# A change to a kernel

A Trainium2 kernel in raw Bass. Each change is traced through the code before it is run; then its result is given, and at the end why.

## The inputs

From the reference program:

~~~python
kernel_name = 'mk_xattn_ffn_d4_seqx_r4_4eba3b'
~~~

The reference program's inputs, by name, type and shape:

~~~text
x: float32 [4, 1024, 256]
ctx_1024: float32 [4, 77, 256]
mask_BxS2_if0: int32 [4, 77]
mask_BxS2_ik0: int32 [4, 77]
L0_xattn_Wq: float32 [256, 256]
L0_xattn_Wk: float32 [128, 256]
L0_xattn_Wv: float32 [256, 256]
L0_xattn_Wo: float32 [256, 256]
L0_xattn_lambda_q1: float32 [128]
L0_xattn_lambda_k1: float32 [128]
L0_xattn_lambda_q2: float32 [128]
L0_xattn_lambda_k2: float32 [128]
L0_ffn_ln1_g: float32 [256]
L0_ffn_ln1_b: float32 [256]
L0_ffn_ln2_g: float32 [256]
L0_ffn_ln2_b: float32 [256]
L0_ffn_Wq: float32 [256, 256]
L0_ffn_bq: float32 [256]
L0_ffn_Wk: float32 [256, 256]
L0_ffn_bk: float32 [256]
L0_ffn_Wv: float32 [256, 256]
L0_ffn_bv: float32 [256]
L0_ffn_Wp: float32 [256, 256]
L0_ffn_bp: float32 [256]
L0_ffn_gate_W: float32 [256, 8]
L0_ffn_gate_b: float32 [8]
L0_ffn_exp_W1: float32 [8, 256, 1024]
L0_ffn_exp_b1: float32 [8, 1024]
L0_ffn_exp_W2: float32 [8, 1024, 256]
L0_ffn_exp_b2: float32 [8, 256]
L1_xattn_Wq: float32 [256, 256]
L1_xattn_Wk: float32 [256, 256]
L1_xattn_Wv: float32 [256, 256]
L1_xattn_Wo: float32 [256, 256]
L1_xattn_bo: float32 [256]
L1_ffn_W1: float32 [1024, 256]
L1_ffn_b1: float32 [1024]
L1_ffn_W2: float32 [256, 1024]
L1_ffn_b2: float32 [256]
L2_xattn_Wq: float32 [256, 256]
L2_xattn_bq: float32 [256]
L2_xattn_Wk: float32 [256, 256]
L2_xattn_bk: float32 [256]
L2_xattn_Wv: float32 [256, 256]
L2_xattn_bv: float32 [256]
L2_xattn_Wo: float32 [256, 256]
L2_xattn_bo: float32 [256]
L2_ffn_W_exp: float32 [256, 1024]
L2_ffn_b_exp: float32 [1024]
L2_ffn_up_weights: float32 [10, 512, 2, 2]
L2_ffn_up_bias: float32 [1024]
L2_ffn_down_weights: float32 [10, 512, 2, 2]
L2_ffn_W_con: float32 [1024, 256]
L2_ffn_b_con: float32 [256]
L2_ffn_down_bias: float32 [256]
L3_xattn_q_w: float32 [256, 256]
L3_xattn_q_b: float32 [256]
L3_xattn_k_w: float32 [256, 256]
L3_xattn_k_b: float32 [256]
L3_xattn_v_w: float32 [256, 256]
L3_xattn_v_b: float32 [256]
L3_ffn_Wq: float32 [256, 1024]
L3_ffn_bq: float32 [1024]
L3_ffn_Wk: float32 [256, 1024]
L3_ffn_bk: float32 [1024]
L3_ffn_Wv: float32 [256, 1024]
L3_ffn_bv: float32 [1024]
L3_ffn_Wr: float32 [256, 16]
L3_ffn_br: float32 [16]
L3_ffn_Wo: float32 [256, 256]
L3_ffn_bo: float32 [256]
~~~

## The kernel

This version passes the check below. Parts that the changes do not touch are left out, as marked.

~~~python
from contextlib import ExitStack
import concourse.bass as bass
from concourse import mybir
import numpy as np
P = 128
NB, T, D, TC = 4, 1024, 256, 77
NT = T // P
KD = D // P
CH = 512
HID = 4 * D
NM = HID // P
NE = 8
NH, DH = 16, 16
NG, GH = 4, 4
# ... lines 15 to 20 left out
WS = 64.0
BIG = 60000.0
MAGIC = 1.5 * 2.0 ** 23
QB = 127.0
MROW = 96
NP = 5
TCH = CH // P
# ... lines 28 to 33 left out
F32, F16, I32, U32 = mybir.dt.float32, mybir.dt.float16, mybir.dt.int32, mybir.dt.uint32
# ... lines 35 to 45 left out
FLAT_N, PAD_N = KD * D, GH * D
# ... lines 47 to 51 left out
        self.phase, self.batch = 0, 0
    def full(self, key, batch=None):
# ... lines 54 to 56 left out
        key = self.full(key)
        if (name, key) in self.value:
# ... lines 59 to 61 left out
    def at(self, name, key, batch=None):
# ... lines 63 to 70 left out
        for kt in range(NT):
# ... lines 72 to 145 left out
        for kt in range(NT):
# ... lines 147 to 160 left out
def build(nc, A, out, known, stages):
    led = Ledger(known)
    with ExitStack() as ctx:
        def sb(name, shape, dt):
            return ctx.enter_context(nc.sbuf_tensor(name, shape, dt))
        def dram(name, shape, dt):
            return nc.dram_tensor(name, shape, dt, kind="Internal").ap()
# ... lines 168 to 171 left out
        Wexp = sb("butterflied_W_exp", [P, KD, HID], F32)
        RT = sb("butterflied_W_con_turned", [P, NM, D], F32)
        X = sb("x_tokens", [P, NT, D], F32)
        H = sb("h_tokens", [P, NT, D], F32)
        XT = sb("x_channels_hi_lo", [P, 2, KD, T], F16)
        QS = sb("q_stack", [P, 2, GH, T], F16)
        KS = sb("k_stack", [P, 2, GH, T], F16)
        KX = sb("k_stack_context", [MROW + 2, len(XL), NH, TX], F16)
# ... lines 180 to 192 left out
        BC = sb("bias_columns", [P, NBC], F32)
# ... lines 194 to 198 left out
        epsc = sb("eps_zero_minus_magic", [P, 3], F32)
# ... lines 200 to 279 left out
        XTm = XT[:, :, :, :].rearrange("p s k c -> p (s k c)")[:, 0:2 * 2 * KD * TILE].rearrange("p (n s k c) -> p n s k c", n=2, s=2, k=KD)
# ... lines 281 to 286 stand in the diff
        cts = ksf[:, 640:640 + NB * KD * TC].bitcast(F16).rearrange("p (s b k c) -> p s b k c", s=2, b=NB, k=KD)
# ... lines 288 to 300 left out
        XNc = [area(32 * c + 28, TCH * D).rearrange("p (t d) -> p t d", d=D) for c in range(2)]
        hb = [area(32 * c, 2 * HID).rearrange("p (n c) -> p n c", n=2) for c in range(2)]
        hr = [area(32 * c + 8, 2 * HID).rearrange("p (n c) -> p n c", n=2) for c in range(2)]
        hq = [area(32 * c + 16, 2 * HID, F16).rearrange("p (n c) -> p n c", n=2) for c in range(2)]
        hqT = [area(32 * c + 20, 2 * HID, F16).rearrange("p (n c) -> p n c", n=2) for c in range(2)]
        xq = [area(32 * c + 24, TCH * D, F16).rearrange("p (t d) -> p t d", d=D) for c in range(2)]
# ... lines 307 to 311 left out
        Wsel = area(18, 3 * 2 * KD * D, F16).rearrange("p (w s k d) -> p w s k d", w=3, s=2, k=KD)
# ... lines 313 to 334 left out
        d_ctxw = dram("scr_ctx_weights", [P, len(CTXW), 2 * FLAT_N], F16)
        d_kx = dram("scr_k_context", [NB + 1, 2, len(XL) * KD, P, TC], F16)
        d_vx = dram("scr_v_context", [NB + 1, TC, len(XL), D], F32)
        d_mask = dram("scr_mask", [NB + 1, NH, TC], F16)
        d_q = dram("scr_q", [2, KD * P, T], F16)
        d_k = dram("scr_k", [2, KD * P, T], F16)
# ... lines 341 to 349 stand in the diff
        sems = {n: ctx.enter_context(nc.semaphore("s_" + n)) for n in names}
# ... lines 351 to 357 left out
        def did(name, *key):
            inc = 16 if name[:3] in ("ld_", "st_") else 1
            return sems[name], led.mark(name, key, inc)
        def of(name, *key, batch=None):
            return sems[name], led.at(name, key, batch)
# ... lines 363 to 400 left out
        def tokens(c, t=None):
            return slice(c * CH, (c + 1) * CH) if t is None else slice(c * CH + t * P, c * CH + (t + 1) * P)
# ... lines 403 to 408 left out
        def _(sp):
# ... lines 410 to 455 left out
            def load_keys(kx, vx, mask):
                for n, s in enumerate((0, 1, 0)):
                    sp.dma_start(KX[16 * n:16 * n + 16, :, :, 0:TC].rearrange("i l h c -> i (l h) c"),
                                 kx[s].rearrange("n p c -> (n p) c").rearrange("(h i) c -> i h c", i=DH)).then_inc(*did("ld_kx", "k", n))
# ... lines 460 to 474 stand in the diff
                n = NT if L == "F3" else GH * NT
                for s in range(2):
                    r = slice(MROW + s, MROW + s + 1)
# ... lines 478 to 484 stand in the diff
                w = n * T // P
# ... lines 486 to 489 left out
            def spill_half(L, n, dst, src, m):
                sp.wait_ge(*of("dve", L, n + "lo", m))
                sp.dma_start(dst[:, m * P:(m + 1) * P].rearrange("s p c -> p s c"), src[:, :, m]).then_inc(*did(f"st_{n}{m}", L))
# ... lines 493 to 497 left out
            def chain_step(kind, L, c, *i):
                if kind == "Q":
                    m, = i
                    sp.wait_ge(*of("dve", L, "qlo", c, m))
                    sp.dma_start(d_q[:, m * P:(m + 1) * P, tokens(c)].rearrange("s p c -> p s c"), qhlc[c][:, :, m]).then_inc(*did(f"st_qc{m}{c}", L))
                elif kind == "LD":
                    m, = i
                    sp.wait_ge(*of(f"st_qc{m}{c}", L))
                    for n, s in enumerate((0, 0, 1)):
                        sp.dma_start(chunk_stack[m][16 * n:16 * n + 16, c],
                                     d_q[s, m * P:(m + 1) * P, tokens(c)].rearrange("(h i) c -> i h c", i=DH)).then_inc(*did(f"ld_qc{m}{c}", L, n))
# ... lines 509 to 514 left out
            def own_attention(L):
                spill(L, 0)
                stacks(L, True, 0)
                spill_half(L, "q", d_q, qhl, 1)
                spill_half(L, "k", d_k, khl, 1)
# ... lines 520 to 536 stand in the diff
                            sp.wait_ge(*of("pe", "B0", "ST", NG - 1, NT - 1, GH - 1, batch=b - 1))
                        if i:
# ... lines 539 to 543 left out
                    sp.dma_start(d_moe[2 * b + 1, w], w_split[:, w].rearrange("p s c -> p (s c)")).then_inc(*did(f"st_wexp{w}", 1))
                sp.dma_start(QS[48:MROW, :, :, :], A["c_qs"]).then_inc(*did("ld_const", 1))
# ... lines 546 to 551 stand in the diff
                    sp.dma_start(KVW[:, 2:].rearrange("p w s k d -> p w (s k d)"), d_ctxw[:, 2:]).then_inc(*did("ld_kvw"))
                    sp.dma_start(maskr, A["mask"][0:NB].unsqueeze(0)).then_inc(*did("ld_kvw", "mask"))
                    for n in range(NB):
                        sp.dma_start(ct4[:, n], A["ctxT"][n:n + 1].rearrange("o (k p) c -> p (o k) c", p=P)).then_inc(*did("ld_kvw", "context", n))
                if b + 1 < NB:
                    sp.wait_ge(*of("pe", "B0", "PV", NG - 1, NT - 1, 1))
# ... lines 558 to 598 left out
                sp.dma_start(b1t[i % 4], A["exp_b1"][bass.ds(e, 1)].rearrange("o p m -> p (o m)")).then_inc(*did(f"ld_b1{i % 4}", i))
# ... lines 600 to 605 stand in the diff
            for i in range(NTILE):
# ... lines 607 to 609 left out
                if i == 2:
                    sp.wait_ge(*of("ld_const", 0))
# ... lines 612 to 617 left out
            with sp.Fori(0, NB) as b:
                bs = bass.ds(b, 1)
                sp.dma_start(QS[48:MROW, :, :, :], A["c_qs"]).then_inc(*did("ld_const", 1))
                sp.dma_start(KS[48:MROW, :, :, :], A["c_qs"]).then_inc(*did("ld_const", 3))
# ... lines 622 to 655 left out
        def _(pe):
            holder, turn = {}, {"A": 0, "S": 0, "SB": 0}
            def claim(kind, *key):
                name = kind
                if kind in turn:
                    ring = ("S0", "S1", "B0", "B1") if kind == "SB" else (kind + "0", kind + "1")
                    name = ring[turn[kind] % len(ring)]
                    turn[kind] += 1
                led.slot[led.full(key)] = name
                if name in holder:
                    reader = led.known.freed[holder[name]] if known else None
                    pe.wait_ge(sems[reader[0] if known else "act"], led.known.value[reader] if known else 1)
                holder[name] = led.full(key)
                return SLOT[name]
# ... lines 670 to 672 left out
            def split3(o, left, right, first, last, **kw):
                pe.matmul(o, left[0], right[0], start=first, stop=False, **kw)
                pe.matmul(o, left[0], right[1], start=False, stop=False, **kw)
                return pe.matmul(o, left[1], right[0], start=False, stop=last, **kw)
# ... lines 677 to 680 left out
            def parts(t, *i):
                return t[(slice(None), 0) + i], t[(slice(None), 1) + i]
# ... lines 683 to 708 left out
            for k in range(KD):
                for m in range(NM):
                    mm = pe.transpose(flat[:, 2 * HID + k * HID + m * P:2 * HID + k * HID + (m + 1) * P], rows_e[:, m, k * P:(k + 1) * P], identf[:])
            mm.then_inc(once["pe"], 1)
            batch_end(pe, "pe")
            def busy(s, n):
                for _ in range(n):
                    pe.matmul(s[:, 0:CH], ident[:], Wq1[:, 0, 0:CH], start=True, stop=True)
# ... lines 717 to 729 stand in the diff
                        mm = split3(s[:, c * CH:(c + 1) * CH], weight(k), parts(XT, k, slice(c * CH, (c + 1) * CH)), k == 0, k == KD - 1)
                mm.then_inc(*did("pe", *key))
            def wflat(name, m):
                return lambda k: (Wf[:, wi[name], 0, k, m * P:(m + 1) * P], Wf[:, wi[name], 1, k, m * P:(m + 1) * P])
            def context_key(name, k, a, b):
                return KVW[:, ci[name], 0, k, a:b], KVW[:, ci[name], 1, k, a:b]
            def expert_places(b):
                now, led.batch = led.batch, b
                s = claim("S", "RT", "places")
                pe.wait_ge(*of("dve", "RT", "chosen"))
                pe.matmul(s[:, 0:NT * NE], before_p, chosen, start=True, stop=True)
                pe.matmul(s[:, NT * NE:2 * NT * NE], onesf[:], chosen, start=True, stop=True).then_inc(*did("pe", "RT", "places"))
# ... lines 742 to 758 left out
            def output_last(L, g, on, w):
                pe.wait_ge(*of("dve", L, "onlo", g))
                for t in range(NT):
                    mm = split3(banks[t // 2][:, (t % 2) * D:(t % 2 + 1) * D], parts(on, g, slice(t * P, (t + 1) * P)),
                                (w[0:on.shape[0], 0, g, :], w[0:on.shape[0], 1, g, :]), False, True, skip_group_check=True)
                    if t % 2:
# ... lines 765 to 771 stand in the diff
                    for k in range(KD):
                        split3(s[:, 0:D], parts(XT, k, slice(t * P, (t + 1) * P)),
# ... lines 774 to 776 left out
                ring = {s[1:]: n % NP for n, s in enumerate(s for s in steps if s[0] == "ST")}
                for step in steps:
# ... lines 779 to 809 stand in the diff
                            if a >= (c + 1) * CH:
# ... lines 811 to 817 stand in the diff
                    elif kind == "PV":
# ... lines 819 to 823 left out
                        if c == 0 or kt >= NT // 2:
                            pe.wait_ge(*of("act", L, "exp", g, kt, GH - 1))
# ... lines 826 to 846 left out
            def difference_attention():
# ... lines 848 to 852 left out
                for k in range(KD):
                    mm = split3(s[:, 0:TC], context_key("A0k", k, 0, P), parts(CT, k, slice(0, TC)), k == 0, k == KD - 1)
                mm.then_inc(*did("pe", "K0"))
                s = claim("S", "V0")
                for k in range(KD):
# ... lines 858 to 881 stand in the diff
                    mm.then_inc(*did("pe", "A", "O", m))
                for t in range(NT):
# ... lines 884 to 892 stand in the diff
                    mm.then_inc(*did("pe", "A", "W", t))
# ... lines 894 to 909 left out
            def chain_step(kind, N, c, *i):
# ... lines 911 to 979 left out
                elif kind == "W":
# ... lines 981 to 983 left out
                    pe.wait_ge(*of("dve", L, "olo", c))
                    for n in range(2):
                        o = s[:, n * D:(n + 1) * D]
                        for k in range(KD):
                            split3(o, parts(XT, k, tokens(c, 2 * p + n)), (Wf[:, wi[L + "o"], 0, k, :], Wf[:, wi[L + "o"], 1, k, :]), k == 0, False)
                        mm = bias_rows(o, L + "o", P)
                    mm.then_inc(*did("pe", L, "W", c, p))
                elif kind == "XQ":
                    s = claim("SB", "L1", "XQ", c)
# ... lines 993 to 999 stand in the diff
                elif kind == "H1":
                    t, = i
                    s = claim("A", "L1", "H1", c, t)
                    busy(s, 1)
# ... lines 1004 to 1105 left out
            led.phase, led.batch = 2, 0
            with pe.Fori(0, NB):
# ... lines 1108 to 1125 stand in the diff
                    for k in range(KD):
                        split3(s[:, 0:D], parts(XT, k, slice(t * P, (t + 1) * P)), (Wsel[:, 2, 0, k, :], Wsel[:, 2, 1, k, :]), k == 0, False)
                    pe.matmul(s[:, 0:D], ident[0:1, 0:1].to_broadcast([1, P]), bvh[:, 0, :], start=False, stop=False)
                    pe.matmul(s[:, 0:D], ident[0:1, 0:1].to_broadcast([1, P]), bvh[:, 1, :], start=False, stop=True).then_inc(*did("pe", "F3", "v", t))
                pe.wait_ge(*of("ld_const", 4))
                for step in last_attention_steps():
                    kind = step[0]
                    h = step[1] if len(step) > 1 else None
                    if kind == "S":
# ... lines 1135 to 1138 left out
                        pe.matmul(s[:], QS[:, 0, h, t * P:(t + 1) * P], KS[:, 0, h, c * CH:(c + 1) * CH], start=True, stop=False)
# ... lines 1140 to 1153 stand in the diff
                            mm = pe.matmul(s[:, c * CH:(c + 1) * CH], KS[0:MROW + 2, 1, h, kt * P:(kt + 1) * P],
                                           QS[0:MROW + 2, 1, h, c * CH:(c + 1) * CH], start=False, stop=True)
                        mm.then_inc(*did("pe", "F3", "ST", h, kt))
# ... lines 1157 to 1178 left out
        def _(act):
# ... lines 1180 to 1209 left out
            def x_affine(N, g_, b_):
                for c in range(2):
# ... lines 1212 to 1214 left out
                    for k in range(KD):
                        act.activation(tmp[:, k * CH:(k + 1) * CH], slot("T", N, c)[:, k * CH:(k + 1) * CH], ACT.Identity,
                                       bias=BC[:, bc[b_] + k:bc[b_] + k + 1], scale=BC[:, bc[g_] + k:bc[g_] + k + 1]
                                       ).then_inc(*(frees("act", "T", N, c) if k else did("act", N, "x0", c)))
            def q_k_f32(L):
                before = None
                for m in range(KD):
                    for n in ("q", "k"):
# ... lines 1223 to 1226 left out
                        act.activation(tmp, slot(L, n, m), ACT.Identity, bias=BC[:, bc[L + n] + m:bc[L + n] + m + 1],
                                       scale=(0.25 if n == "q" else 1.0) / WS).then_inc(*frees("act", L, n, m))
# ... lines 1229 to 1263 left out
            def own_attention(L):
                q_k_f32(L)
                act.wait_ge(*of("dve", L, "ones"))
                for t in range(NT):
                    act.wait_ge(*of("pe", L, "v", t))
                    act.activation(VP[:, t, :, 0:DH], slot(L, "v", t)[:, 0:D].rearrange("p (h d) -> p h d", d=DH), ACT.Copy,
                                   scale=1.0 / WS).then_inc(*did("act", L, "vp", t))
                    released((L, "v", t), "act", (L, "vp", t))
                exps(L, own_attention_steps(led.batch > 0))
            def context_keys():
                act.wait_ge(*of("ld_kvw", "context", NB - 1))
                act.activation(cts[:, 0], ct4, ACT.Copy).then_inc(*did("act", "cts_hi"))
                for n in range(NB):
                    for l, L in enumerate(XL):
                        for m in range(KD):
# ... lines 1279 to 1282 left out
                            act.activation(kxf[:, n % 2, l * KD + m], slot("KX", n, l, m)[:, 0:TC], ACT.Identity, bias=b_,
                                           scale=1.0 / WS).then_inc(*frees("act", "KX", n, l, m))
# ... lines 1285 to 1288 left out
            def chain_step(kind, N, c, *i):
                L = N
                if kind == "LN":
                    act.wait_ge(*of("dve", N, "mv", c))
                    act.activation(sd[:, TCH * c:TCH * (c + 1)], mv[:, TCH * c:TCH * (c + 1), 1], ACT.Sqrt, bias=epsc[:, 0:1],
                                   scale=1.0).then_inc(*did("act", N, "sd", c))
# ... lines 1295 to 1298 left out
                elif kind == "T":
                    act.wait_ge(*of("pe", "T", N, c))
                    act.activation(XT[:, 0, :, tokens(c)], both(slot("T", N, c)), ACT.Copy).then_inc(*did("act", N, "xhi", c))
                elif kind == "Q":
# ... lines 1303 to 1305 left out
                    act.activation(tmpc[c][:, m], slot(L, "q", c, m), ACT.Identity, bias=b_, scale=0.25 / WS).then_inc(*frees("act", L, "q", c, m))
                elif kind == "ST":
                    g, jp = i
                    n = 2 * g + jp
                    act.wait_ge(*of("pe", L, "ST", c, g, jp))
# ... lines 1311 to 1320 left out
                elif kind == "BK":
# ... lines 1322 to 1327 stand in the diff
                elif kind == "QZ":
                    t, = i
                    act.wait_ge(*of("dve", "L1", "h", c, t))
# ... lines 1331 to 1337 stand in the diff
                elif kind == "HQ":
# ... lines 1339 to 1342 left out
                    act.activation(hqT[c][:, t % 2], slot("L1", "HQ", c, t).bitcast(F16)[:, 0:HID], ACT.Copy).then_inc(*did("act", "L1", "hqT", c, t))
                    released(("L1", "HQ", c, t), "act", ("L1", "hqT", c, t))
                elif kind == "G":
                    m, = i
                    act.wait_ge(*of("pe", "L2", "G", c, m))
                    act.activation(gT[c][:, m], slot("L2", "G", c, m)[:, 0:CH], ACT.Gelu, bias=upb[:, m:m + 1], scale=1.0).then_inc(*did("act", "L2", "g", c, m))
                    released(("L2", "G", c, m), "act", ("L2", "g", c, m))
            def difference_attention():
# ... lines 1351 to 1354 left out
                act.activation(KP0[:, 0, 0:TC], slot("K0")[:, 0:TC], ACT.Copy, scale=1.0 / WS).then_inc(*did("act", "kp0hi"))
                act.wait_ge(*of("pe", "V0"))
                act.activation(VP0[0:TC, 0, :], slot("V0")[0:TC, 0:D], ACT.Copy, scale=1.0 / WS).then_inc(*did("act", "vp0hi"))
# ... lines 1358 to 1364 left out
                for t in range(NT):
# ... lines 1366 to 1368 left out
                    for h in range(2):
                        act.activation(E0[:, t % 2, h], slot("A", "S", t)[:, h * TC:(h + 1) * TC], ACT.Exp, bias=sm[:, 2 * t + h:2 * t + h + 1],
                                       scale=1.0, accum_out=sm[:, 16 + 2 * t + h:17 + 2 * t + h]
# ... lines 1372 to 1385 left out
            def experts():
                def rows_affine(i):
# ... lines 1388 to 1390 left out
                    for k in range(KD):
                        act.activation(turned[:, i % 2, k], slot("T", i)[:, k * TILE:(k + 1) * TILE], ACT.Identity,
                                       bias=BC[:, bc["ln2_b"] + k:bc["ln2_b"] + k + 1], scale=BC[:, bc["ln2_g"] + k:bc["ln2_g"] + k + 1]
                                       ).then_inc(*(frees("act", "T", i) if k else did("act", "x0", i)))
                rows_affine(0)
                for i in range(NTILE):
                    for m in range(NM):
# ... lines 1398 to 1403 left out
                        act.activation(midf[:, n % 3], slot("U", i, m)[:, 0:TILE], ACT.Gelu, bias=b1t[i % 4][:, m:m + 1],
                                       scale=1.0 / WS).then_inc(*frees("act", "U", i, m))
# ... lines 1406 to 1425 left out
            with act.Fori(0, NB):
# ... lines 1427 to 1440 left out
                for m in range(KD):
                    for w, n in enumerate("qk"):
# ... lines 1443 to 1446 left out
                        act.activation(tmp, slot("F3", n, m), ACT.Identity, bias=bsel[:, 2 * m + w:2 * m + w + 1],
                                       scale=gcol[:, 4 + 2 * m + w:5 + 2 * m + w]).then_inc(*frees("act", "F3", n, m))
# ... lines 1449 to 1528 left out
        def _(dve):
# ... lines 1530 to 1628 left out
            def step(*key):
                return did("dve", *key)
# ... lines 1631 to 1688 left out
                    dve.scalar_tensor_tensor(q0[:, 1, h], slot("A", "Q", h), float(P) ** -0.5 / WS, q0[:, 0, h], ALU.mult,
                                             ALU.subtract).then_inc(*step("A", "qlo", h))
# ... lines 1691 to 1696 left out
                        dve.tensor_reduce(sm[:, 2 * t:2 * t + 2], slot("A", "S", t)[:, 0:2 * TC].rearrange("p (h c) -> p h c", h=2), AX, ALU.max,
                                          negate=True).then_inc(*step("A", "m", t))
# ... lines 1699 to 1703 left out
                        dve.tensor_tensor(sm[:, 48 + u:49 + u], sm[:, 33 + 2 * u:34 + 2 * u], lamt[:, 5:6], ALU.mult).then_inc(*step("A", "r1", u))
                        dve.wait_ge(*of("dve", "A", "r1", u))
                        dve.tensor_scalar(A0[:, u], E0[:, u % 2, 1], sm[:, 48 + u:49 + u], None, ALU.mult).then_inc(*step("A", "p1", u))
# ... lines 1707 to 1710 left out
                dve.tensor_tensor(AT0[0:TC, 1], slot("A", "PT")[0:TC], AT0[0:TC, 0], ALU.subtract).then_inc(*step("A", "ptlo"))
# ... lines 1712 to 1714 left out
                    dve.tensor_tensor(AO0[:, 1, m], slot("A", "O", m), AO0[:, 0, m], ALU.subtract).then_inc(*step("A", "olo", m))
# ... lines 1716 to 1719 left out
                dve.tensor_scalar(sm[:, 128:136], sm[:, 120:128], (1.0 - LAM0) / WS, None, ALU.mult).then_inc(*step("A", "rw"))
# ... lines 1721 to 1725 left out
                    dve.scalar_tensor_tensor(X[:, t], slot("A", "W", t)[:, 0:D], sm[:, 128 + t:129 + t], H[:, t], ALU.mult,
                                             ALU.add).then_inc(*step("A", "x", t))
# ... lines 1728 to 1735 left out
                    dve.tensor_reduce(mpart[:, j * NT + t, c:c + 1], slot(L, "S", g, t, j, c)[:, 0:n], AX,
                                      ALU.max).then_inc(*frees("dve", L, "S", g, t, j, c))
# ... lines 1738 to 1746 left out
                dve.tensor_copy(mrow[0:n, g % 2, 0], slot(L, "MT", g)[0:n, 0:P]).then_inc(*step(L, "mhi", g))
                dve.wait_ge(*of("dve", L, "mhi", g))
                dve.tensor_tensor(mrow[0:n, g % 2, 1], slot(L, "MT", g)[0:n, 0:P], mrow[0:n, g % 2, 0], ALU.subtract).then_inc(*step(L, "mrow", g))
# ... lines 1750 to 1792 left out
            def chunk_stats(N, c, t):
                dve.bn_stats(stats[:, TCH * c + t], X[:, TCH * c + t]).then_inc(*step(N, "bn", c, t))
            def ternary_input(c):
                a = slice(TCH * c, TCH * (c + 1))
                dve.wait_ge(*of("dve", "L1", "xn", c, TCH - 1))
                dve.tensor_reduce(sm[:, 0:8][:, a], XNc[c], AX, ALU.max, apply_absolute_value=True).then_inc(*step("L1", "amax", c))
                dve.wait_ge(*of("dve", "L1", "amax", c))
                dve.tensor_scalar(sm[:, 0:8][:, a], sm[:, 0:8][:, a], EPS, None, ALU.max).then_inc(*step("L1", "xs", c))
# ... lines 1801 to 1803 left out
                dve.tensor_scalar(sm[:, 16:24][:, a], sm[:, 8:16][:, a], QB, None, ALU.mult).then_inc(*step("L1", "xm", c))
                dve.tensor_scalar(sm[:, 24:32][:, a], sm[:, 0:8][:, a], wsc[:, 2:3], None, ALU.mult).then_inc(*step("L1", "xsc", c))
                dve.wait_ge(*of("dve", "L1", "xsc", c))
# ... lines 1807 to 1818 stand in the diff
                dve.wait_ge(*of("act", "L1", "gelu", c, t))
                dve.tensor_reduce(sm[:, a:a + 1], hb[c][:, t % 2], AX, ALU.max, apply_absolute_value=True).then_inc(*step("L1", "ha", c, t))
                dve.wait_ge(*of("dve", "L1", "ha", c, t))
                dve.tensor_scalar(sm[:, a:a + 1], sm[:, a:a + 1], EPS, None, ALU.max).then_inc(*step("L1", "hs", c, t))
                dve.wait_ge(*of("dve", "L1", "hs", c, t))
                dve.reciprocal(sm[:, b_:b_ + 1], sm[:, a:a + 1]).then_inc(*step("L1", "hrc", c, t))
                dve.tensor_scalar(sm[:, c_:c_ + 1], sm[:, a:a + 1], wsc[:, 3:4], None, ALU.mult).then_inc(*step("L1", "hsc", c, t))
                dve.wait_ge(*of("dve", "L1", "hrc", c, t))
                dve.tensor_scalar(sm[:, m_:m_ + 1], sm[:, b_:b_ + 1], QB, None, ALU.mult).then_inc(*step("L1", "hm", c, t))
                dve.wait_ge(*of("dve", "L1", "hm", c, t))
# ... lines 1829 to 1836 stand in the diff
                    if N == "C":
                        for t in range(TCH):
                            dve.bn_stats(stats[:, TCH * c + t], H[:, TCH * c + t]).then_inc(*step(N, "bn", c, t))
                    for t in range(TCH):
                        dve.wait_ge(*of("dve", N, "bn", c, t))
                        dve.bn_aggr(mv[:, TCH * c + t], stats[:, TCH * c + t]).then_inc(*(step(N, "mv", c) if t == TCH - 1 else step(N, "ag", c, t)))
                elif kind == "XN":
# ... lines 1844 to 1847 left out
                    for t in range(TCH):
                        n = TCH * c + t
                        dve.tensor_scalar(XNc[c][:, t], src[:, n], mv[:, n, 0:1], rstd[:, n:n + 1], ALU.subtract, ALU.mult).then_inc(*step(N, "xn", c, t))
                    if N == "L1":
                        ternary_input(c)
                elif kind == "T" and N != "L2":
# ... lines 1854 to 1856 left out
                    dve.tensor_tensor(XT[:, 1, :, tokens(c)], both(slot("T", N, c)), XT[:, 0, :, tokens(c)], ALU.subtract).then_inc(*step(N, "xlo", c))
# ... lines 1858 to 1865 left out
                    dve.tensor_reduce(mine, slot(L, "S", c, g, t)[:, 0:GH * TC].rearrange("p (j c) -> p j c", c=TC), AX, ALU.max,
                                      negate=True).then_inc(*frees("dve", L, "S", c, g, t))
# ... lines 1868 to 1871 left out
                    dve.tensor_copy(mrowc[:, c, p, 0], slot(L, "MT", c, p)[0:n, 0:P]).then_inc(*step(L, "mhi", c, p))
                    dve.wait_ge(*of("dve", L, "mhi", c, p))
                    dve.tensor_tensor(mrowc[:, c, p, 1], slot(L, "MT", c, p)[0:n, 0:P], mrowc[:, c, p, 0], ALU.subtract).then_inc(*step(L, "mrow", c, p))
# ... lines 1875 to 1884 left out
                        dve.tensor_tensor(tmpc[c][:, p].rearrange("p (n d) -> p n d", d=DH), heads[:, :, 0:DH], inverse, ALU.mult).then_inc(*step(L, "on", c, p))
# ... lines 1886 to 1918 left out
                    dve.scalar_tensor_tensor(hb[c][:, t % 2], slot("L1", "H1", c, t), sm[:, n:n + 1], b1b, ALU.mult, ALU.add).then_inc(*step("L1", "h", c, t))
# ... lines 1920 to 1926 left out
                    dve.scalar_tensor_tensor(X[:, n], slot("L1", "H2", c, t)[:, 0:D], sm[:, 48 + n:49 + n], X[:, n], ALU.mult, ALU.add).then_inc(*step("L1", "x1", c, t))
                    released(("L1", "H2", c, t), "dve", ("L1", "x1", c, t))
                    dve.wait_ge(*of("dve", "L1", "x1", c, t))
                    dve.tensor_tensor(X[:, n], X[:, n], b2b, ALU.add).then_inc(*step("L1", "x", c, t))
# ... lines 1931 to 1970 left out
                dve.tensor_tensor(gap, maxv[:, :, 1], maxv[:, :, 0], ALU.subtract).then_inc(*step("RT", "gap"))
# ... lines 1972 to 1976 left out
                dve.tensor_tensor(chosen.rearrange("p (t e) -> p t e", e=NE), eq[0], eq[1], ALU.add).then_inc(*step("RT", "chosen"))
# ... lines 1978 to 1986 left out
                dve.tensor_copy(entry[:, :, :, 1].rearrange("p t i -> p i t"), gw).then_inc(*step("RT", "weights"))
                dve.tensor_scalar(entry[:, :, :, 0].bitcast(I32), idf.unsqueeze(2).broadcast_to([P, NT, 2]), float(b * T), None, ALU.add).then_inc(*step("RT", "ids"))
# ... lines 1989 to 1999 left out
                dve.tensor_copy(slots_now[:], slot_all[:, b]).then_inc(*step("RT", "entry"))
# ... lines 2001 to 2018 left out
                tables_step("idle", dve.scalar_tensor_tensor(tile_j, over[:, :, NE - 1], float(REGION // TILE), tile_j, ALU.mult, ALU.add))
# ... lines 2020 to 2034 left out
                        dve.tensor_scalar(yt[:, i % 2, c], slot("D", i, c // 2)[:, (c % 2) * D:(c % 2 + 1) * D], taken[i % 4][:, c, 1:2], None,
                                          ALU.mult).then_inc(*step("y", i, c))
# ... lines 2037 to 2107 left out
                    dve.scalar_tensor_tensor(Wsel[:, w, 1], Wst[:, w], WS, Wsel[:, w, 0], ALU.mult, ALU.subtract).then_inc(*step("F", "wsel_lo", w))
# ... lines 2109 to 2120 left out
                        dve.tensor_reduce(mpart[:, t, c:c + 1], slot("F3", "S", h, t, c), AX, ALU.max).then_inc(*frees("dve", "F3", "S", h, t, c))
# ... lines 2122 to 2234 left out
~~~

## The check

Each version is built for the chip and then run in the instruction-level simulator with its race detector on. The run must end, and the outputs must be finite and agree with the reference within bounds. A version can fail by a data race, a semaphore race, a deadlock, NaN or inf, wrong values, a read of memory that it has not written, or a refusal by the build. The simulator fills memory that was never written with NaN and refuses most reads of bytes that still belong to an earlier tile. The race detector takes semaphore waits and drains, with what follows from them, as order. Queue order serves between TensorE's matmuls and transposes, except in the row-tile case below; on another engine it does not order a compute instruction's write after an earlier compute instruction's read, whatever the distance. It also counts as data races, when nothing orders them, two engines on one PSUM bank and 32-partition quadrant, reads included; two matmuls from different row tiles of one tiling mode into one bank and quadrant; and two Pool instructions in which different Q7 cores both read or both write the same 16 partitions, the cores being counted from each operand's start partition. A wait on an engine's compute instruction covers its earlier compute instructions. Most reads of SBUF or PSUM bytes last written under another tensor's name are refused, padding included.

## Change 1, to the kernel above

~~~diff
--- before.py
+++ after.py
@@ -281,6 +281,8 @@
         q_f32 = QS[:, :, :, :].rearrange("p b h c -> p (b h c)").bitcast(F32)
         turned = q_f32[:, 0:2 * KD * TILE].rearrange("p (n k c) -> p n k c", n=2, k=KD)
         yt = q_f32[:, 2 * KD * TILE:2 * KD * TILE + 2 * TC4 * D].rearrange("p (n c d) -> p n c d", n=2, c=TC4)
+        stack_q = [QS[:, 0], QS[:, 1], Wexp[:, :, :].rearrange("p k n -> p (k n)").bitcast(F16).rearrange("p (h c) -> p h c", h=GH)]
+        stack_k = [KS[:, 0], KS[:, 1], RT[:, :, :].rearrange("p m d -> p (m d)").bitcast(F16).rearrange("p (h c) -> p h c", h=GH)]
         ksf = KS[:, :, :, :].rearrange("p b h c -> p (b h c)").bitcast(F32)
         qsf = QS[:, :, :, :].rearrange("p b h c -> p (b h c)").bitcast(F32)
         ct4 = ksf[:, 0:NB * KD * TC].rearrange("p (b k c) -> p b k c", b=NB, k=KD)
@@ -341,9 +343,11 @@
         d_xn = dram("scr_x_normalised", [NB * T + TILE, D], F32)
         d_s = dram("scr_x", [NB + 1, T, D], F32)
         d_tab = dram("scr_taken", [ROWS, 2], F32)
+        d_up = dram("scr_butterflied_W_exp", [P, KD * HID], F32)
+        d_down = dram("scr_butterflied_W_con", [P, NM * D], F32)
         d_moe = dram("scr_expert_weights", [NE, 2, P, 2 * KD * HID], F16)
         names = ["pe", "act", "dve", "pool", "ld_next", "ld_kvw", "ld_const", "ld_kx", "st_kx0", "st_kx1", "st_vx0", "st_vx1", "st_mask", "ld_rows12", "st_q0", "st_q1", "st_k0", "st_k1",
-                 "ld_stack0", "ld_stack1", "ld_m0", "ld_m1", "ld_wexp0", "ld_wexp1", "ld_wexp2", "st_wexp0", "st_wexp1",
+                 "ld_stack0", "ld_stack1", "ld_stack2", "st_l2", "ld_l2", "ld_m0", "ld_m1", "ld_wexp0", "ld_wexp1", "ld_wexp2", "st_wexp0", "st_wexp1",
                  "st_xn", "st_s", "st_tab", "ld_tab0", "ld_tab1", "ld_tab2", "ld_tab3", "ld_b10", "ld_b11", "ld_b12", "ld_b13", "ld_pick0", "ld_pick1",
                  "st_y", "ld_sel", "st_out"] + [f"{n}{g}" for n in ("ld_s", "ld_r") for g in range(NG)] + [
                  f"{n}{p}{c}" for n in ("st_qc", "ld_qc", "ld_mc") for p in range(2) for c in range(2)]
@@ -460,15 +464,15 @@
                 sp.dma_start(KX[48:49, 2, :, 0:TC], mask).then_inc(*did("ld_kx", "mask"))
                 sp.dma_start(VX[0:TC, :, :, 0:DH].rearrange("c l h d -> c (l h) d"), vx.rearrange("c l (h d) -> c (l h) d", d=DH)).then_inc(*did("ld_kx", "v"))
             def stacks(L, own, g):
-                buf = g % 2
-                if g >= 2:
-                    sp.wait_ge(*of("pe", L, "ST", g - 2, NT - 1 if own else 0, GH - 1))
+                buf = g % 3
+                if g >= 3:
+                    sp.wait_ge(*of("pe", L, "ST", g - 3, NT - 1 if own else 0, GH - 1))
                 for n, s in enumerate((0, 0, 1)):
-                    sp.dma_start(QS[16 * n:16 * n + 16, buf],
+                    sp.dma_start(stack_q[buf][16 * n:16 * n + 16],
                                  d_q[s, g * GH * DH:(g + 1) * GH * DH].rearrange("(h i) c -> i h c", i=DH)).then_inc(*did(f"ld_stack{buf}", L, g, "q", n))
                 if own:
                     for n, s in enumerate((0, 1, 0)):
-                        sp.dma_start(KS[16 * n:16 * n + 16, buf],
+                        sp.dma_start(stack_k[buf][16 * n:16 * n + 16],
                                      d_k[s, g * GH * DH:(g + 1) * GH * DH].rearrange("(h i) c -> i h c", i=DH)).then_inc(*did(f"ld_stack{buf}", L, g, "k", n))
             def max_rows(L, g):
                 sp.wait_ge(*of("dve", L, "mrow", g))
@@ -478,7 +482,7 @@
                     if L == "F3":
                         dst = QS[r, 1, g, :].rearrange("s (n q) -> s n q", q=P)
                     else:
-                        dst = QS[r, g % 2].rearrange("s h (t q) -> s (h t) q", q=P)
+                        dst = stack_q[g % 3][r].rearrange("s h (t q) -> s (h t) q", q=P)
                     sp.dma_start(dst, mrow[0:n, g % 2, s]).then_inc(*did(f"ld_m{g % 2}", L, g, s))
             def sums(L, ot, g, rows):
                 n = len(range(*rows.indices(P)))
@@ -520,17 +524,21 @@
                 stacks(L, True, 1)
                 sp.wait_ge(*of("st_q1", L))
                 sp.wait_ge(*of("st_k1", L))
+                stacks(L, True, 2)
                 max_rows(L, 0)
                 for g in range(NG):
                     if g:
                         sums(L, OT[g - 1], g - 1, slice(DH, P, QUARTER))
                     if g + 1 < NG:
                         max_rows(L, g + 1)
-                    if g + 2 < NG:
-                        stacks(L, True, g + 2)
+                    if g + 3 < NG:
+                        stacks(L, True, g + 3)
                 sums(L, OT[NG - 1], NG - 1, slice(DH, P, QUARTER))
             for b in range(NB):
                 led.phase, led.batch = 0, b
+                if b == 0:
+                    sp.dma_start(d_up, Wexp[:, :, :].rearrange("p k n -> p (k n)")).then_inc(*did("st_l2", 0))
+                    sp.dma_start(d_down, RT[:, :, :].rearrange("p m d -> p (m d)")).then_inc(*did("st_l2", 1))
                 for i in range(2):
                     for w in range(2):
                         if i == 0 and w == 0 and b:
@@ -546,6 +554,10 @@
                 for w in range(2):
                     sp.wait_ge(*of(f"st_wexp{w}", 1))
                 sp.dma_start(KS[48:MROW + 2, :, :, :], A["c_ks"]).then_inc(*did("ld_const", 2))
+                if b == 0:
+                    sp.wait_ge(*of("st_l2", 1))
+                    sp.dma_start(stack_q[2][48:MROW], A["c_qs"][:, 0]).then_inc(*did("ld_const", 5))
+                    sp.dma_start(stack_k[2][48:MROW + 2], A["c_ks"][:, 0]).then_inc(*did("ld_const", 6))
                 own_attention("B0")
                 if b + 1 == NB:
                     sp.wait_ge(*of("pe", "B0", "PV", NG - 1, NT - 1, 1))
@@ -600,6 +612,8 @@
             for i in range(3):
                 tile_table(i)
                 tile_weights(i)
+            sp.dma_start(Wexp[:, :, :].rearrange("p k n -> p (k n)"), d_up).then_inc(*did("ld_l2", 0))
+            sp.dma_start(RT[:, :, :].rearrange("p m d -> p (m d)"), d_down).then_inc(*did("ld_l2", 1))
             sp.dma_start(KX[:MROW + 2], A["c_kx"]).then_inc(*did("ld_const", 0))
             sp.dma_start(b1b, A["L1_b1"].partition_broadcast(P)).then_inc(*did("ld_rows12", 0))
             sp.dma_start(b2b, A["L1_b2"].partition_broadcast(P)).then_inc(*did("ld_rows12", 1))
@@ -717,13 +731,15 @@
             def turn_x(N):
                 for c in range(2):
                     s = claim("A", "T", N, c)
+                    busy(s, 2 if c else 16)
                     for t in range(4 * c, 4 * c + 4):
                         pe.wait_ge(*of("dve", N, "xn", t))
                         for k in range(KD):
                             mm = pe.transpose(s[:, k * CH + t % 4 * P:k * CH + (t % 4 + 1) * P], XN[N][:, t, k * P:(k + 1) * P], identf[:])
                     mm.then_inc(*did("pe", "T", N, c))
-            def project(N, key, weight):
+            def project(N, key, weight, idle=0):
                 s = claim("A", *key)
+                busy(s, idle)
                 for c in range(2):
                     pe.wait_ge(*of("dve", N, "xlo", c))
                     for k in range(KD):
@@ -765,7 +781,7 @@
                         mm.then_inc(*did("pe", L, "W", t // 2))
             def own_attention(N, L):
                 for m in range(KD):
-                    project(N, (L, "q", m), wflat(L + "q", m))
+                    project(N, (L, "q", m), wflat(L + "q", m), 0 if m else 8)
                     project(N, (L, "k", m), wflat(L + "k", m))
                 for t in range(NT):
                     s = claim("S", L, "v", t)
@@ -779,31 +795,35 @@
                     kind = step[0]
                     g = step[1] if len(step) > 1 else None
                     if g is not None:
-                        buf = g % 2
+                        buf, mbuf = g % 3, g % 2
                     if kind == "S":
                         t, j = step[2:]
                         if t == 0 and j == 0:
                             pe.wait_ge(*of(f"ld_stack{buf}", L, g, "k", 2))
                             pe.wait_ge(*of("ld_const", 2))
+                            if g == 2 and led.batch == 0:
+                                pe.wait_ge(*of("ld_const", 6))
                         keys = (t + 1) * P
                         for c in range((keys + CH - 1) // CH):
                             n = min(CH, keys - c * CH)
                             s = claim("S" if g else "SB", L, "S", g, t, j, c)
                             on_edge = c * CH + n == keys
-                            mm = pe.matmul(s[:, 0:n], QS[0:MROW, buf, j, t * P:(t + 1) * P], KS[0:MROW, buf, j, c * CH:c * CH + n],
+                            mm = pe.matmul(s[:, 0:n], stack_q[buf][0:MROW, j, t * P:(t + 1) * P], stack_k[buf][0:MROW, j, c * CH:c * CH + n],
                                            start=True, stop=not on_edge)
                             if on_edge:
                                 mm = pe.matmul(s[:, n - P:n], big[:], causal[:, 0, :], start=False, stop=True)
                             mm.then_inc(*did("pe", L, "S", g, t, j, c))
                     elif kind == "MT":
                         s = claim("S", L, "MT", g)
+                        busy(s, 1 if g else 4)
                         pe.wait_ge(*of("dve", L, "negm", g))
                         pe.transpose(s[0:GH * NT, 0:P], negm[:, g % 2, :], identf[:]).then_inc(*did("pe", L, "MT", g))
                     elif kind == "ST":
                         kt, j = step[2:]
+                        s = claim("A", L, "ST", g, kt, j)
                         if kt == 0 and j == 0:
-                            pe.wait_ge(*of(f"ld_m{buf}", L, g, 1))
-                        s = claim("A", L, "ST", g, kt, j)
+                            busy(s, 2 if g else 12)
+                            pe.wait_ge(*of(f"ld_m{mbuf}", L, g, 1))
                         q0_ = kt * P
                         for c in range(2):
                             a = max(q0_, c * CH)
@@ -811,7 +831,7 @@
                                 continue
                             o = s[:, a:(c + 1) * CH]
                             edge = a == q0_
-                            mm = pe.matmul(o, KS[0:MROW + 2, buf, j, kt * P:(kt + 1) * P], QS[0:MROW + 2, buf, j, a:(c + 1) * CH], start=True, stop=not edge)
+                            mm = pe.matmul(o, stack_k[buf][0:MROW + 2, j, kt * P:(kt + 1) * P], stack_q[buf][0:MROW + 2, j, a:(c + 1) * CH], start=True, stop=not edge)
                             if edge:
                                 mm = pe.matmul(s[:, a:a + P], big[:], causal[:, 1, :], start=False, stop=True)
                         mm.then_inc(*did("pe", L, "ST", g, kt, j))
@@ -858,24 +878,29 @@
                     mm = split3(s[0:TC, 0:D], parts(CT, k, slice(0, TC)), context_key("A0v", k, 0, D), k == 0, k == KD - 1)
                 mm.then_inc(*did("pe", "V0"))
                 for h in range(2):
-                    project("A", ("A", "Q", h), wflat("A0q", h))
-                pe.wait_ge(*of("dve", "A", "kp0"))
-                pe.wait_ge(*of("dve", "A", "qlo", 1))
+                    project("A", ("A", "Q", h), wflat("A0q", h), 0 if h else 8)
                 for t in range(NT):
                     s = claim("S", "A", "S", t)
+                    busy(s, 2 if t else 30)
+                    if t == 0:
+                        pe.wait_ge(*of("dve", "A", "kp0"))
+                        pe.wait_ge(*of("dve", "A", "qlo", 1))
                     for h in range(2):
                         mm = split3(s[:, h * TC:(h + 1) * TC], (q0[:, 0, h, t * P:(t + 1) * P], q0[:, 1, h, t * P:(t + 1) * P]),
                                     parts(KP0, slice(0, TC)), True, True)
                     mm.then_inc(*did("pe", "A", "S", t))
                 s = claim("A", "A", "PT")
+                busy(s, 6)
                 for t in range(NT):
                     pe.wait_ge(*of("dve", "A", "p", t))
                     mm = pe.transpose(s[0:TC, t * P:(t + 1) * P], A0[:, t, :], identf[:])
                 mm.then_inc(*did("pe", "A", "PT"))
-                pe.wait_ge(*of("dve", "A", "ptlo"))
-                pe.wait_ge(*of("dve", "A", "vp0"))
                 for m in range(KD):
                     s = claim("A", "A", "O", m)
+                    if m == 0:
+                        busy(s, 10)
+                        pe.wait_ge(*of("dve", "A", "ptlo"))
+                        pe.wait_ge(*of("dve", "A", "vp0"))
                     for c in range(2):
                         mm = split3(s[:, c * CH:(c + 1) * CH], (VP0[0:TC, 0, m * P:(m + 1) * P], VP0[0:TC, 1, m * P:(m + 1) * P]),
                                     (AT0[0:TC, 0, c * CH:(c + 1) * CH], AT0[0:TC, 1, c * CH:(c + 1) * CH]), True, True)
@@ -884,9 +909,11 @@
                     s = claim("S", "A", "N", t)
                     split3(s[:, 0:D], (AT0[0:TC, 0, t * P:(t + 1) * P], AT0[0:TC, 1, t * P:(t + 1) * P]),
                            (VP0[0:TC, 0, :], VP0[0:TC, 1, :]), True, True).then_inc(*did("pe", "A", "N", t))
-                pe.wait_ge(*of("dve", "A", "olo", 1))
                 for t in range(NT):
                     s = claim("S", "A", "W", t)
+                    if t == 0:
+                        busy(s, 4)
+                        pe.wait_ge(*of("dve", "A", "olo", 1))
                     for k in range(KD):
                         mm = split3(s[:, 0:D], parts(AO0, k, slice(t * P, (t + 1) * P)),
                                     (Wf[:, wi["A0o"], 0, k, :], Wf[:, wi["A0o"], 1, k, :]), k == 0, k == KD - 1)
@@ -993,7 +1020,7 @@
                     busy(s, 6 if c else 14)
                     s = s.bitcast(F16)
                     for t in range(TCH):
-                        pe.wait_ge(*of("dve", "L1", "xq", c, t))
+                        pe.wait_ge(*of("act", "L1", "xq", c, t // 2 * 2))
                         for k in range(KD):
                             mm = pe.transpose(s[:, k * CH + t * P:k * CH + (t + 1) * P], xq[c][:, t, k * P:(k + 1) * P], ident[:])
                     mm.then_inc(*did("pe", "L1", "XQ", c))
@@ -1108,18 +1135,28 @@
                 for step in chain:
                     chain_step(*step)
                 s = claim("S", "F", "R")
+                busy(s, 4)
                 pe.wait_ge(*of("dve", "F", "xmean", 1))
                 for c in range(2):
                     for k in range(KD):
                         mm = pe.matmul(s[0:1, 0:NH], xmean[:, c, k:k + 1], F3Wr[:, k, :], start=c + k == 0, stop=c + k == KD)
                 mm.then_inc(*did("pe", "F", "R"))
                 s = claim("S", "F", "G")
+                busy(s, 8)
                 pe.wait_ge(*of("dve", "F", "gates"))
                 pe.matmul(s[:, 0:HS], onesf[0:1, :], rt[0:1, 48:48 + HS], start=True, stop=True).then_inc(*did("pe", "F", "G"))
                 for m in range(KD):
                     for w, n in enumerate("qk"):
+                        s = claim("A", "F3", n, m)
+                        if m + w == 0:
+                            busy(s, 30)
                         pe.wait_ge(*of("dve", "F", "wsel_lo", w))
-                        project("F", ("F3", n, m), lambda k: (Wsel[:, w, 0, k, m * P:(m + 1) * P], Wsel[:, w, 1, k, m * P:(m + 1) * P]))
+                        pe.wait_ge(*of("dve", "F", "xlo", 1))
+                        for c in range(2):
+                            for k in range(KD):
+                                mm = split3(s[:, c * CH:(c + 1) * CH], (Wsel[:, w, 0, k, m * P:(m + 1) * P], Wsel[:, w, 1, k, m * P:(m + 1) * P]),
+                                            parts(XT, k, tokens(c)), k == 0, k == KD - 1)
+                        mm.then_inc(*did("pe", "F3", n, m))
                 pe.wait_ge(*of("dve", "F", "bv_lo"))
                 for t in range(NT):
                     s = claim("S", "F3", "v", t)
@@ -1140,14 +1177,16 @@
                         pe.matmul(s[:], QS[0:MROW, 1, h, t * P:(t + 1) * P], KS[0:MROW, 1, h, c * CH:(c + 1) * CH],
                                   start=False, stop=True).then_inc(*did("pe", "F3", "S", h, t, c))
                     elif kind == "MT":
+                        s = claim("S", "F3", "MT", h)
+                        busy(s, 0 if h else 6)
                         pe.wait_ge(*of("dve", "F3", "negm", h))
-                        s = claim("S", "F3", "MT", h)
                         pe.transpose(s[0:NT, 0:P], negm[:, h % 2, 0:NT], identf[:]).then_inc(*did("pe", "F3", "MT", h))
                     elif kind == "ST":
                         kt = step[2]
+                        s = claim("A", "F3", "ST", h, kt)
                         if kt == 0:
+                            busy(s, 0 if h else 10)
                             pe.wait_ge(*of(f"ld_m{h % 2}", "F3", h, 1))
-                        s = claim("A", "F3", "ST", h, kt)
                         for c in range(2):
                             pe.matmul(s[:, c * CH:(c + 1) * CH], KS[:, 0, h, kt * P:(kt + 1) * P], QS[:, 0, h, c * CH:(c + 1) * CH],
                                       start=True, stop=False)
@@ -1322,6 +1361,9 @@
                     act.wait_ge(*of("pe", L, "BK", c))
                     act.activation(XT[:, 0, :, tokens(c)], both(slot(L, "BK", c)), ACT.Copy).then_inc(*did("act", L, "ohi", c))
                 elif kind == "XQ":
+                    for t in range(0, TCH, 2):
+                        act.wait_ge(*of("dve", "L1", "xr1", c, t + 1))
+                        act.activation(xq[c][:, t:t + 2], XNc[c][:, t:t + 2], ACT.Identity, bias=epsc[:, 2:3], scale=1.0).then_inc(*did("act", "L1", "xq", c, t))
                     act.wait_ge(*of("pe", "L1", "XQ", c))
                     act.activation(xqT[c].rearrange("p k c -> p (k c)"), slot("L1", "XQ", c).bitcast(F16)[:, 0:KD * CH], ACT.Copy).then_inc(*did("act", "L1", "xqT", c))
                     released(("L1", "XQ", c), "act", ("L1", "xqT", c))
@@ -1331,7 +1373,7 @@
                     act.activation(hb[c][:, t % 2], hb[c][:, t % 2], ACT.Gelu).then_inc(*did("act", "L1", "gelu", c, t))
                 elif kind == "HR":
                     t, = i
-                    act.wait_ge(*of("dve", "L1", "hr2", c, t))
+                    act.wait_ge(*of("dve", "L1", "hr1", c, t))
                     if t >= 2:
                         act.wait_ge(*of("pe", "L1", "HQ", c, t - 2))
                     act.activation(hq[c][:, t % 2], hr[c][:, t % 2], ACT.Identity, bias=epsc[:, 2:3], scale=1.0).then_inc(*did("act", "L1", "hq", c, t))
@@ -1807,12 +1849,6 @@
                 for t in range(TCH):
                     n = 16 + TCH * c + t
                     dve.tensor_scalar(XNc[c][:, t], XNc[c][:, t], sm[:, n:n + 1], MAGIC, ALU.mult, ALU.add).then_inc(*step("L1", "xr1", c, t))
-                for t in range(TCH):
-                    dve.wait_ge(*of("dve", "L1", "xr1", c, t))
-                    dve.tensor_scalar(XNc[c][:, t], XNc[c][:, t], -MAGIC, QB, ALU.add, ALU.min).then_inc(*step("L1", "xr2", c, t))
-                for t in range(TCH):
-                    dve.wait_ge(*of("dve", "L1", "xr2", c, t))
-                    dve.tensor_scalar(xq[c][:, t], XNc[c][:, t], -QB - 1.0, None, ALU.max).then_inc(*step("L1", "xq", c, t))
             def quantise(c, t):
                 n = TCH * c + t
                 a, b_, c_, m_ = 32 + n, 40 + n, 48 + n, 56 + n
@@ -1829,8 +1865,6 @@
                 if t >= 2:
                     dve.wait_ge(*of("act", "L1", "hq", c, t - 2))
                 dve.tensor_scalar(hr[c][:, t % 2], hb[c][:, t % 2], sm[:, m_:m_ + 1], MAGIC, ALU.mult, ALU.add).then_inc(*step("L1", "hr1", c, t))
-                dve.wait_ge(*of("dve", "L1", "hr1", c, t))
-                dve.tensor_scalar(hr[c][:, t % 2], hr[c][:, t % 2], MAGIC - QB - 1.0, MAGIC + QB, ALU.max, ALU.min).then_inc(*step("L1", "hr2", c, t))
             def chain_step(kind, N, c, *i):
                 L, src = N, H if N == "C" else X
                 if kind == "LN":
~~~

### Trace

1. Hunks, in the order of the diff.
 - Views: `stack_q`/`stack_k`, each with three entries. Entry 2 is `Wexp` or `RT` seen as F16.
 - DRAM `d_up`, `d_down`; semaphores `ld_stack2`, `st_l2`, `ld_l2`.
 - `stacks`: ring of 2 becomes 3, and the wait is on `g - 3`. `max_rows` uses `stack_q[g % 3]`.
 - SP `own_attention`: `stacks(L, True, 2)` issued early, then `g + 3`.
 - SP phase 0, b = 0: stores of `Wexp` and `RT`; constants into entry 2 as `ld_const` keys 5 and 6.
 - SP before the tile loop: reload of both tensors on `ld_l2`.
 - PE: `busy` fillers, moved claims and waits, `buf`/`mbuf`, and a wait on `ld_const` 6.
 - PE `XQ` waits on act; the F3 q/k projection is written out per chunk.
 - ACT makes `xq` and reads `hr1`; the DVE steps `xr2`, `xq` and `hr2` go.

2. Shapes. `Wexp` is [128, 2, 1024] F32, so 2048 words, or 4096 halves, per partition. `GH * T` = 4 * 1024 = 4096, so `(h c)` with h=4 gives c=1024. `RT` is [128, 8, 256], also 2048 words. Both views fit exactly, and a view keeps its tensor's name. No SBUF is added.

3. Rows of entry 2. Are all rows the matmuls read written?
 - `stacks` writes 16n to 16n+15 for n = 0..2, so rows 0-47.
 - `stack_q[2][48:MROW]` gets `c_qs[:, 0]`: 48 rows, [48, 4, 1024].
 - `stack_k[2][48:MROW + 2]` gets rows 48-97.
 - `max_rows` writes query rows 96 and 97.
 - S reads 0:96 and ST reads 0:98, so every row has a writer. Rows 98-127 keep old weights and are not read. This closes.

4. Ring by hand. g = 0, 1, 2 go to entries 0, 1, 2 without a wait; g = 3 goes to entry 0.
 - `stacks(L, True, 3)` runs in the g = 0 trip and waits for ST 0's last step, `NT - 1`, `GH - 1`.
 - `max_rows(L, 3)` comes in the g = 2 trip, later in SP's program, so rows 96-97 of entry 0 are free too.
 - Across batches, SP has waited on `of("pe", "B0", "ST", NG - 1, NT - 1, GH - 1, batch=b - 1)`. TensorE matmuls complete in program order, so that covers the earlier ST of g = 2.
 - The ST wait uses `mbuf = g % 2`, matching `ld_m{g % 2}`. Deadlock? g = 3's load now waits on ST 0 rather than ST 1, which is a weaker demand. This closes.

5. Store before overwrite. `st_l2` 0 and 1 bring 16 each; `sp.wait_ge(*of("st_l2", 1))` waits for both, 32, before keys 5 and 6 write the tensors. `stacks(L, True, 2)` comes later in SP's program. No overwrite can overtake the stores. The order of the stores after the making of `Wexp` and `RT` rests on left-out lines around `batch_end`.

6. `ld_const` at b = 0. Increments of 16 are marked in SP order:
 - key 1, `QS[48:MROW, ...]`: value 16;
 - key 2, `KS[48:MROW + 2, ...]`: value 32;
 - key 5, `stack_q[2]`: 48;
 - key 6, `stack_k[2]`: 64.
 Key 0 is issued in the later phase. An offset from an unseen earlier increment would shift all four equally.
 PE waits, at t = 0 and j = 0 of each group, `pe.wait_ge(*of("ld_const", 2))`, so 32 for g = 0. The wait for 6 applies only at `g == 2`.

7. Question: can keys 5 and 6 help meet the 32? After the key 2 DMA, SP executes only `sp.wait_ge(*of("st_l2", 1))` before issuing 5 and 6. The hunk prints these lines next to each other. `st_l2` says nothing of keys 1 and 2, and nothing makes key 5 wait for PE's wait either: PE's group 0 also needs `ld_stack0`, whose DMAs SP issues after 5 and 6. So SP has normally already issued 5 and 6 when PE reaches the wait.
 The Trainium skill's DMA page says that completion is not FIFO per issuing engine, and that two DMAs in flight on one semaphore can let a wait pass before the intended DMA has landed. Keys 1 and 5 alone add up to 32, without key 2. PE's wait for 32 then does not stand for key 2.

8. Does anything else order key 2 before that S matmul? The other wait there is `of(f"ld_stack{buf}", L, g, "k", 2)`, on different DMAs. It does not say which increments meet the 32 on `ld_const`. Before the change, key 2 was the last `ld_const` increment of batch 0's attention, so 32 meant both had landed; batch 1's next one lies behind a wait on the previous batch's ST. Other printed waits likewise take the last key: `"k", 2`, `max_rows`' s = 1, `"context", NB - 1`. The suspicion stands: the wait can be met by different increments.

9. `ld_l2`. The reloads into `Wexp` and `RT` increment it; no added line waits on it. Whether the phase boundary waits on every semaphore is in left-out lines, so this stays open. The overwrite itself follows SP's last-batch wait on B0's PV, after all ST reads.

10. L1 quantisation. ACT waits `xr1, c, t + 1` for t = 0 and 2, then writes two rows of `xq`, with bias `epsc[:, 2:3]`, the minus MAGIC column. PE's `t // 2 * 2` gives 0, 0, 2, 2, which are marked keys. `xr1` is scaled by 127 over the row maximum, so the values stay within about ±127 and the removed clamp was idle. `HR` waits `hr1`, the only remaining writer of `hr` before it; the reuse guard `hq, c, t - 2` remains.

11. Fillers. `busy` writes `s[:, 0:CH]` of a slot after its claim, on TensorE, and the real work starts with `start=True` or a transpose. For the moved ST and MT claims, the claim's own wait frees the slot before the filler writes. The written-out F3 projection waits on `"F", "xlo", 1`, which follows chunk 0 on DVE. When `Wq1` is first written is left out.

12. Weighing. The aliased stack rows looked riskiest, but their row and ring accounting closes. The fault met first is in batch 0: keys 5 and 6 in flight on `ld_const` while PE waits for key 2's value, with no order between. It is present on every schedule as a missing order. The `ld_l2` question is later and undecided. The forecast is that the detector reports a semaphore race on `ld_const`.

Verdict before the run: it fails with a semaphore race (chance of passing: 17 in 100).

### Result

The version failed with a semaphore race.

~~~text
SemaphoreRace: PE (I-3160) waits for semaphore $106 s_ld_const >= 32, which can be met by SP (I-128) (incremented it to 32) and also by SP (I-131) (incremented it to 64): on hardware the wait may pass after either.
~~~

## Why change 1 failed

Another version passed the same check. Against the failing version:

~~~diff
--- before.py
+++ after.py
@@ -347,7 +347,7 @@
         d_down = dram("scr_butterflied_W_con", [P, NM * D], F32)
         d_moe = dram("scr_expert_weights", [NE, 2, P, 2 * KD * HID], F16)
         names = ["pe", "act", "dve", "pool", "ld_next", "ld_kvw", "ld_const", "ld_kx", "st_kx0", "st_kx1", "st_vx0", "st_vx1", "st_mask", "ld_rows12", "st_q0", "st_q1", "st_k0", "st_k1",
-                 "ld_stack0", "ld_stack1", "ld_stack2", "st_l2", "ld_l2", "ld_m0", "ld_m1", "ld_wexp0", "ld_wexp1", "ld_wexp2", "st_wexp0", "st_wexp1",
+                 "ld_stack0", "ld_stack1", "ld_stack2", "st_l2", "ld_l2", "ld_const3", "ld_m0", "ld_m1", "ld_wexp0", "ld_wexp1", "ld_wexp2", "st_wexp0", "st_wexp1",
                  "st_xn", "st_s", "st_tab", "ld_tab0", "ld_tab1", "ld_tab2", "ld_tab3", "ld_b10", "ld_b11", "ld_b12", "ld_b13", "ld_pick0", "ld_pick1",
                  "st_y", "ld_sel", "st_out"] + [f"{n}{g}" for n in ("ld_s", "ld_r") for g in range(NG)] + [
                  f"{n}{p}{c}" for n in ("st_qc", "ld_qc", "ld_mc") for p in range(2) for c in range(2)]
@@ -556,8 +556,8 @@
                 sp.dma_start(KS[48:MROW + 2, :, :, :], A["c_ks"]).then_inc(*did("ld_const", 2))
                 if b == 0:
                     sp.wait_ge(*of("st_l2", 1))
-                    sp.dma_start(stack_q[2][48:MROW], A["c_qs"][:, 0]).then_inc(*did("ld_const", 5))
-                    sp.dma_start(stack_k[2][48:MROW + 2], A["c_ks"][:, 0]).then_inc(*did("ld_const", 6))
+                    sp.dma_start(stack_q[2][48:MROW], A["c_qs"][:, 0]).then_inc(*did("ld_const3", 0))
+                    sp.dma_start(stack_k[2][48:MROW + 2], A["c_ks"][:, 0]).then_inc(*did("ld_const3", 1))
                 own_attention("B0")
                 if b + 1 == NB:
                     sp.wait_ge(*of("pe", "B0", "PV", NG - 1, NT - 1, 1))
@@ -802,7 +802,7 @@
                             pe.wait_ge(*of(f"ld_stack{buf}", L, g, "k", 2))
                             pe.wait_ge(*of("ld_const", 2))
                             if g == 2 and led.batch == 0:
-                                pe.wait_ge(*of("ld_const", 6))
+                                pe.wait_ge(*of("ld_const3", 1))
                         keys = (t + 1) * P
                         for c in range((keys + CH - 1) // CH):
                             n = min(CH, keys - c * CH)
~~~

In batch 0, SP issues the `c_qs` load on `ld_const` key 1 (value 16) and the `c_ks` load on key 2 (value 32). After only `sp.wait_ge(*of("st_l2", 1))` it issues keys 5 and 6 on the same semaphore (48 and 64). PE's `pe.wait_ge(*of("ld_const", 2))` asks for 32. Nothing makes SP hold 5 and 6 until PE has passed that wait or until key 2 has landed, so their increments can supply part of the 32 in place of key 2's. The message names this: >= 32 met by I-128, which took it to 32, or by I-131, which took it to 64. That I-131 is the `stack_k[2]` load follows from the value.

The rule comes from the message and from the Trainium skill's DMA page: completion is not FIFO per issuing engine, and two DMAs in flight sharing one semaphore can let a wait pass early.

The repair moves both loads to a new semaphore, `ld_const3`, and PE's g = 2 wait with them. `ld_const` then gets no increment past 32 there, so 32 needs both DMAs. This cures the fault.

The DMA page reports stale data on trn2 from such sharing; this kernel was not run on a chip.

The trace in hindsight. The forecast was right. Steps 6 to 8 decided it: the counts 16, 32, 48, 64 and the missing order match the message's 32 and 64.

Step 10's "the removed clamp was idle" fits the printed lines: the row maximum and the factor `QB` are printed for both `xr1` and `hr1`, and a row scaled by 127 over its maximum and rounded to whole numbers by adding `MAGIC` stays within -127 to 127, inside the removed bounds of -128 and 127. One link was inferred: the reciprocal used for `xr1` stands in left-out lines, while that for `hr1` is printed.

The pass of the other version, which keeps the rest, settles for the check the doubts about `ld_l2`, the clamp, the fillers' `Wq1` and the stores' order. Steps 5, 9 and 11 rested on left-out lines.

To carry over. When a change adds DMAs to an existing semaphore, list every earlier wait on it and check that the new DMAs are issued only after that wait has passed, or only after the DMAs it counts have landed; otherwise their increments can meet it.
